# A change to a kernel

A Trainium2 kernel in raw Bass. Each change is traced through the code before it is run; then its result is given, and at the end why.

## The inputs

The reference program's inputs, by name, type and shape:

~~~text
x: float32 [32, 512, 512]
adj: int32 [512, 512]
L0_gnn_W: float32 [512, 256]
L0_gnn_a: float32 [2, 256, 1]
L1_gnn_Wq: float32 [512, 512]
L1_gnn_bq: float32 [512]
L1_gnn_Wk: float32 [512, 512]
L1_gnn_bk: float32 [512]
L1_gnn_Wv: float32 [512, 512]
L1_gnn_bv: float32 [512]
L1_gnn_Wo: float32 [512, 512]
L1_gnn_bo: float32 [512]
~~~

## The kernel

This version passes the check below. Parts that the changes do not touch are left out, as marked.

~~~python
from contextlib import ExitStack
import concourse.bass as bass
from concourse import mybir
ALU = mybir.AluOpType
ACT = mybir.ActivationFunctionType
F32 = mybir.dt.float32
F32R = mybir.dt.float32r
BF16 = mybir.dt.bfloat16
I32 = mybir.dt.int32
P = 128
HEADS = 8
EPS = 1e-5
LEAK = 0.2
MASKED = -3.0e38
HUGE = 3.0e38
HI, LO = 0, 1
PARTS = ((HI, HI), (HI, LO), (LO, HI))
FIRST_LAYER = ["D0", "D1", "D2", "D3", "V0", "V1", "V2", "q4", "k4", "V3", "q1"]
ROUND = ["k1", "O0", "O1", "O2", "O3", "q2", "k2", "W0", "D0", "W1", "D1", "W2", "D2", "W3", "D3",
         "q3", "k3", "V0", "V1", "V2", "q4", "k4", "V3", "q1"]
FIRST_ROUND = [u for u in ROUND if u[0] != "O"]
LAST_ROUND = ["k1", "O0", "O1", "O2", "O3", "q2", "k2", "W0", "W1", "W2", "W3", "q3", "k3"]
END = ["O0", "O1", "O2", "O3"]
RING0 = len(FIRST_LAYER) + len(FIRST_ROUND) - len(ROUND)
SOLO = ["A0", "B0", "A1", "B1", "A2", "B2", "A3", "B3", "N", "C0", "C1", "C2", "C3", "E0", "E1", "E2", "E3"]
NEXT_ONLY = set("ABNCDEV") | {"nbm", "pre", "red", "aexp", "lst", "lrs", "lap", "bo", "evV"}
LAST_ONLY = {"pv", "O", "yst", "yrs", "fin"}
PLAN = {
    (0, 0): ["A0", "k1"], (0, 1): ["pv", "evA1", "B0"], (0, 2): ["A1", "evB1"], (0, 3): ["B1", "O0"],
    (1, 0): ["A2", "O1", "yst0"], (1, 1): ["B2", "O2", "yst1"], (1, 2): ["A3", "O3", "yst2"],
    (1, 3): ["B3", "yst3", "yrs", "q2"],
    (2, 0): ["fin", "nbm", "N", "k2"], (2, 1): ["evA2", "pre0", "pre1", "red0", "red1"],
    (2, 2): ["aexp0", "aexp1", "C0", "evB2"], (2, 3): ["W0", "C1", "pre2", "red2", "D0"],
    (3, 0): ["aexp2", "evW0", "W1", "lst0", "C2", "pre3", "red3", "D1"],
    (3, 1): ["aexp3", "evW1", "W2", "lst1", "C3", "D2"],
    (3, 2): ["evW2", "W3", "lst2", "D3"], (3, 3): ["evW3", "lst3", "lrs", "q3"],
    (4, 0): ["lap", "k3"], (4, 1): ["E0", "evA3", "bo0"], (4, 2): ["E1", "evB3", "bo1"], (4, 3): ["E2", "bo2"],
    (5, 0): ["E3", "V0", "bo3"], (5, 1): ["V1", "evV0"], (5, 2): ["V2", "evV1"], (5, 3): ["evV2", "q4"],
    (6, 0): ["k4"], (6, 1): ["evA4"], (6, 2): ["evB4"], (6, 3): ["V3"],
    (7, 0): ["evV3"], (7, 3): ["q1"],
}
PROLOGUE = ["A0", "B0", "A1", "B1", "A2", "B2", "A3", "B3", "nbm", "N", "pre0", "pre1", "red0", "red1",
            "aexp0", "aexp1", "C0", "C1", "D0", "pre2", "red2", "aexp2", "pre3", "red3", "D1", "C2", "lst0", "aexp3",
            "C3", "lst1", "D2", "D3", "lst2", "lst3", "lrs", "weights", "lap", "E0", "bo0", "E1", "bo1",
            "E2", "bo2", "E3", "bo3", "V0", "V1", "evV0", "V2", "evV1", "evV2", "q4", "k4", "evA4", "evB4",
            "V3", "evV3", "q1"]
ENDING = ["pv", "O0", "O1", "yst0", "O2", "yst1", "O3", "yst2", "yst3", "yrs", "fin"]
class Round:
    def __init__(self, i, k, uses=ROUND, last=True, more=True, load=True):
        self.i, self.k, self.uses = i, k, uses
        self.last, self.more, self.load = last, more, load
        self.prologue = uses is FIRST_LAYER
        self.ring0 = {id(FIRST_LAYER): len(ROUND), id(FIRST_ROUND): len(FIRST_LAYER),
                      id(END): RING0 + len(LAST_ROUND) - len(ROUND)}.get(id(uses), RING0)
    def n(self, per_graph, extra):
        return self.i * (3 * per_graph) + (self.k * per_graph + extra)
    def nx(self, per_graph, extra):
        return self.n(per_graph, per_graph + extra)
    def ring(self, name, extra=0):
        return self.n(len(ROUND), self.ring0 + self.uses.index(name) + extra)
    def bank(self, name):
        return (self.ring0 + self.uses.index(name)) % 2
    def buffer(self, ahead):
        return (self.k + ahead) % 3
    def slot(self, h):
        return (HEADS * self.k + h) % 3
    def rows(self, ahead, tile):
        first = self.n(512, 512 * ahead + P * tile)
        return slice(first, first + P) if isinstance(first, int) else bass.ds(first, P)
    def pieces(self, names):
        for name in names:
            kind, index = (name[:-1], int(name[-1])) if name[-1].isdigit() else (name, 0)
            ahead = kind in NEXT_ONLY or kind in ("q", "k", "evA", "evB") and index == 4 or name == "q1"
            if (self.more or not ahead) and (self.last or kind not in LAST_ONLY):
                yield kind, index
def due(value):
    return not isinstance(value, int) or value > 0
def graph_layers(nc, x, adj, W, a, WqT, bq, WkT, bk, WvT, bv, WoT, bo, out):
    B, N, D = x.shape
    F1 = W.shape[1]
    T = N // P
    C = D // P
    DH = D // HEADS
    SCALE = float(DH) ** -0.5
    assert N == 512 and D == 512 and F1 == 256 and T == 4 and DH == 64 and B % 3 == 2 and B >= 8
    x_rows = x.rearrange("b n d -> (b n) d")
    out_rows = out.rearrange("b n d -> (b n) d")
    with ExitStack() as ctx:
        def sb(name, shape, dt=F32):
            return ctx.enter_context(nc.sbuf_tensor(name, shape, dt))
        def bank(name):
            return ctx.enter_context(nc.psum_tensor(name, [P, 512], F32))
        def sem(name):
            return ctx.enter_context(nc.semaphore(name))
# ... lines 95 to 108 left out
        tokens = [sb(f"tokens{i}", [P, T, D]) for i in range(3)]
# ... lines 110 to 132 left out
        rstd = [sb(f"rstd{i}", [P, T]) for i in range(2)]
        shift = [sb(f"shift{i}", [P, T]) for i in range(2)]
# ... lines 135 to 139 left out
        x_loaded = [sem(f"x_loaded{i}") for i in range(T)]
        y_stored = [sem(f"y_stored{i}") for i in range(T)]
# ... lines 142 to 144 left out
        w_hi, w_lo = sem("w_hi"), sem("w_lo")
        ring_mm, ring_done = sem("ring_mm"), sem("ring_done")
        solo_mm, solo_hi, solo_done = sem("solo_mm"), sem("solo_hi"), sem("solo_done")
        h_lo, terms_ready = sem("h_lo"), sem("terms_ready")
# ... lines 149 to 151 left out
        x1_ready, bo_added = sem("x1_ready"), sem("bo_added")
# ... lines 153 to 164 left out
        y_ready = sem("y_ready")
        SMALL = 6 * 16
        IDENT = 3
        prologue = Round(0, -1, FIRST_LAYER, last=False)
        end = Round(0, B, END, more=False)
        def pair_bank(R, kind, pair):
            if (kind, pair) == ("q", 1):
                return R_bank[1 - R.bank("k1")]
            return R_bank[R.bank(f"{kind}{pair}")]
        def all_rounds(eng, run):
            run(Round(0, 0, FIRST_ROUND, last=False))
            with eng.Fori(0, (B - 5) // 3) as i:
                for k in (1, 2, 3):
                    run(Round(i, k))
            run(Round(0, B - 4))
            run(Round(0, B - 3))
            run(Round(0, B - 2, load=False))
            run(Round(0, B - 1, LAST_ROUND, more=False, load=False))
        def w_stage():
            flat = prob[:, :, :].rearrange("p a b -> p (a b)")[:, 0:C * (F1 + 2)]
            return flat.rearrange("p (c f) -> p c f", c=C)
        def rows_of(h):
            return slice(DH * (h % 2), DH * (h % 2) + DH), slice(DH - DH * (h % 2), 2 * DH - DH * (h % 2))
        block = ctx.enter_context(nc.Block())
        @block.sync
        def _(sp):
            def load_tokens(R, ahead):
                for i in range(T):
                    if R.last:
                        sp.wait_ge(y_stored[i], R.n(16, 0))
                    elif not R.prologue:
                        sp.wait_ge(w_lo, 4)
                    sp.dma_start(tokens[R.buffer(ahead)][:, i, :],
                                 x_rows[R.rows(ahead, i), :]).then_inc(x_loaded[i], 16)
            def double_k(R, pair, which):
                h = 2 * pair + which
                own, other = rows_of(h)
                if which == 0:
                    sp.wait_ge(qk_lo, R.n(8, 2 * pair + 2))
                else:
                    sp.wait_ge(ring_done, R.ring(f"k{pair}", 1))
                sp.dma_start(k_st[other, R.slot(h), :, :].bitcast(F32),
                             k_st[own, R.slot(h), :, :].bitcast(F32)).then_inc(k_twice[which], 16)
            def extra(R, names):
                for kind, i in R.pieces(names):
                    if kind == "evA":
                        double_k(R, i, 0)
                    if kind == "evB":
                        double_k(R, i, 1)
                    if kind == "fin" and R.load:
                        load_tokens(R, 2)
            def run_round(R):
                if not R.last:
                    load_tokens(R, 2)
                for h in range(HEADS):
                    for t in range(T):
                        extra(R, PLAN.get((h, t), []))
            load_tokens(prologue, 1)
            sp.dma_start(w_stage()[:, :, 0:F1], W.rearrange("(c p) f -> p c f", p=P)).then_inc(w_loaded[0], 16)
            for j in range(2):
                sp.dma_start(alpha[:, j, 0:F1], a[j, :, 0].partition_broadcast(P)).then_inc(small_loaded, 16)
            sp.dma_start(bo_wide[:, :], bo.partition_broadcast(P)).then_inc(small_loaded, 16)
            for dst, src in ((bq_col, bq), (bk_col, bk), (bv_col, bv)):
                sp.dma_start(dst[:, :], src).then_inc(small_loaded, 16)
            sp.dma_start(tokens[2][:, :, :].bitcast(I32), adj.rearrange("(t p) k -> p t k", p=P)).then_inc(adj_loaded, 16)
            for j, w in enumerate((WqT, WkT, WvT, WoT)):
                if j == 0:
                    sp.wait_ge(mask_built, 2)
                else:
                    sp.wait_ge(w_lo, j)
                stage = tokens[2] if j % 2 == 0 else prob
                sp.dma_start(stage[:, :, :], w.rearrange("(c p) n -> p c n", p=P)).then_inc(w_loaded[1 + j], 16)
            load_tokens(prologue, 2)
            extra(prologue, PROLOGUE)
            all_rounds(sp, run_round)
            for i in range(T):
                sp.wait_ge(y_stored[i], 16 * B)
        @block.tensor
        def _(pe):
            def ring(R, name):
                if due(R.ring(name, -1)):
                    pe.wait_ge(ring_done, R.ring(name, -1))
                return R_bank[R.bank(name)]
            def solo(R, name):
                if due(R.nx(len(SOLO), SOLO.index(name))):
                    pe.wait_ge(solo_done, R.nx(len(SOLO), SOLO.index(name)))
            def solo_turn(src):
                for c in range(4):
                    last = pe.transpose(L_bank[:, c * P:(c + 1) * P], src[:, c * P:(c + 1) * P], ident[:, :])
                last.then_inc(solo_mm, 1)
            def project(dst, stationary, moving, done):
                todo = [(c, s, m) for c in range(C) for s, m in PARTS]
                for c, s, m in todo:
                    last = pe.matmul(dst, stationary(s, c), moving(m, c), start=(c, s, m) == todo[0],
                                     stop=(c, s, m) == todo[-1])
                last.then_inc(done, 1)
            def piece(R, kind, i):
                name = f"{kind}{i}"
                if kind == "A":
                    pe.wait_ge(x_loaded[i], R.nx(16, 16))
                    solo(R, name)
                    solo_turn(tokens[R.buffer(1)][:, i, :])
                if kind == "B":
                    solo(R, name)
                    project(L_bank[:, 0:F1 + 2], lambda s, c: turned[:, i % 2, s, c, :], lambda m, c: w0[:, m, c, :],
                            solo_mm)
                if kind == "N":
                    pe.wait_ge(nb_wide, R.nx(4, 4))
                    solo(R, kind)
                    solo_turn(n_wide[:, :])
                if kind == "C":
                    pe.wait_ge(a_exp, R.nx(4, i + 1))
                    solo(R, name)
                    solo_turn(alpha[:, i % 2, :])
                if kind == "D":
                    out_b = ring(R, name)
                    pe.wait_ge(solo_done, R.nx(len(SOLO), SOLO.index(f"C{i}") + 1))
                    project(out_b[:, 0:F1], lambda s, c: turned[:, i % 2, s, c, :], lambda m, c: h0[:, m, c, :],
                            ring_mm)
                if kind == "E":
                    pe.wait_ge(x1_ready, R.nx(4, i + 1))
                    solo(R, name)
                    solo_turn(tokens[R.buffer(1)][:, i, :])
                if kind == "weights":
                    pe.wait_ge(w_lo, 5)
                if kind in ("q", "k"):
                    if name == "q4":
                        pe.wait_ge(solo_done, R.nx(len(SOLO), len(SOLO)))
                    c0, w = (i % 4) * P, wq if kind == "q" else wk
                    project(ring(R, name)[:, :], lambda s, c: w[:, s, c, c0:c0 + P], lambda m, c: x1T[:, m, c, :],
                            ring_mm)
                if kind in ("V", "W"):
                    if kind == "V":
                        pe.wait_ge(solo_done, R.nx(len(SOLO), SOLO.index(f"E{i}") + 1))
                    c0 = 0 if kind == "V" else D // 2
                    project(ring(R, name)[:, 0:D // 2], lambda s, c: x1T[:, s, c, i * P:(i + 1) * P],
                            lambda m, c: wv[:, m, c, c0:c0 + D // 2], ring_mm)
                if kind == "O":
                    if i == 0:
                        pe.wait_ge(o_lo, R.n(4, 0))
                    project(ring(R, name)[:, :], lambda s, c: oT[:, s, c, i * P:(i + 1) * P],
                            lambda m, c: wo[:, m, c, :], ring_mm)
                if kind == "pv":
                    weigh(R, -1, 1)
            def scores(R, h, t):
                if t == 0:
                    pe.wait_ge(k_twice[h % 2], R.n(64, 16 * (h // 2 + 1)))
                if due(R.n(32, 4 * h + t - 1)):
                    pe.wait_ge(s_red, R.n(32, 4 * h + t - 1))
                for part in (HI, LO):
                    last = pe.matmul(S_bank[t % 2][:, :], q_st[:, R.slot(h), t * P:(t + 1) * P],
                                     k_st[:, R.slot(h), part, :], start=part == HI, stop=part == LO)
                last.then_inc(s_mm, 1)
# ... lines 318 to 339 left out
            def run_round(R):
                for h in range(HEADS):
                    for t in range(T):
                        turn_probs(R, h, t)
                        if h < HEADS - 1 or R.more:
                            scores(R, h + 1, t)
                        if t == 1 and h > 0:
                            weigh(R, h - 1, 1)
                        if t == 3:
                            weigh(R, h, 0)
                        for kind, i in R.pieces(PLAN.get((h, t), [])):
                            piece(R, kind, i)
            pe.wait_ge(ident_built, IDENT)
            for kind, i in prologue.pieces(PROLOGUE):
                if (kind, i) == ("B", 0):
                    pe.wait_ge(w_lo, 1)
                piece(prologue, kind, i)
            for t in range(T):
                scores(prologue, HEADS, t)
            all_rounds(pe, run_round)
# ... lines 360 to 362 left out
        def _(act):
            def split_hi(dst, src, done):
                act.activation(dst, src, ACT.Copy).then_inc(done, 1)
            def head_hi(R, pair, which):
# ... lines 367 to 370 left out
                for kind, b_col in (("q", bq_col), ("k", bk_col)):
                    ring_mm_value = R.ring("k1") if (kind, pair) == ("q", 1) else R.ring(f"{kind}{pair}", 1)
                    act.wait_ge(ring_mm, ring_mm_value)
                    dst = q_st[own, R.slot(h), :] if kind == "q" else k_st[own, R.slot(h), HI, :]
                    act.activation(dst, pair_bank(R, kind, pair)[own, :], ACT.Identity,
                                   bias=b_col[own, pair % 4:pair % 4 + 1]).then_inc(qk_hi, 1)
            def layer_apply(R, which, ahead, done):
                for j in range(T):
                    t_ap = tokens[R.buffer(ahead)][:, j, :]
                    act.activation(t_ap, t_ap, ACT.Identity, bias=shift[which][:, j:j + 1],
                                   scale=rstd[which][:, j:j + 1]).then_inc(done, 1)
            def piece(R, kind, i):
                name = f"{kind}{i}"
                if kind in ("A", "C"):
                    act.wait_ge(solo_mm, R.nx(len(SOLO), SOLO.index(name) + 1))
                    if name in ("A2", "A3"):
                        act.wait_ge(solo_mm, R.nx(len(SOLO), SOLO.index(f"B{i - 2}") + 1))
                    if name in ("C2", "C3"):
                        act.wait_ge(ring_mm, R.ring(f"D{i - 2}", 1))
                    split_hi(turned[:, i % 2, HI, :, :], L_bank[:, :].rearrange("p (c t) -> p c t", c=C), solo_hi)
                if kind == "B":
                    act.wait_ge(solo_mm, R.nx(len(SOLO), SOLO.index(name) + 1))
                    split_hi(h0[:, HI, i, :], L_bank[:, 0:F1], solo_hi)
                if kind == "pre":
                    if i == 0:
                        act.wait_ge(solo_done, R.nx(len(SOLO), SOLO.index("N") + 1))
                    if i >= 2:
                        act.wait_ge(solo_mm, R.nx(len(SOLO), SOLO.index(f"C{i - 2}") + 1))
                    act.activation(alpha[:, i % 2, :], n_wide[:, :], ACT.Identity,
                                   bias=terms[:, i, 0:1]).then_inc(a_pre, 1)
                if kind == "aexp":
                    act.wait_ge(a_red, R.nx(4, i + 1))
                    act.activation(alpha[:, i % 2, :], alpha[:, i % 2, :], ACT.Exp, bias=a_negmax[:, i:i + 1],
                                   scale=-1.0, accum_out=a_sum[:, i:i + 1]).then_inc(a_exp, 1)
                if kind == "lap":
                    act.wait_ge(ln_pool[0], R.nx(2, 2))
                    layer_apply(R, 0, 1, x1_ready)
                if kind == "E":
                    act.wait_ge(solo_mm, R.nx(len(SOLO), SOLO.index(name) + 1))
                    if i == 0 and not R.prologue:
                        act.wait_ge(ring_mm, R.ring("k3", 1))
                    split_hi(x1T[:, HI, :, i * P:(i + 1) * P], L_bank[:, :].rearrange("p (c t) -> p c t", c=C), solo_hi)
                if kind == "weights":
                    for j, w in enumerate((wq, wk, wv, wo)):
                        act.wait_ge(w_loaded[1 + j], 16)
                        stage = tokens[2] if j % 2 == 0 else prob
                        split_hi(w[:, HI, :, :], stage[:, :, :], w_hi)
                if kind == "evA":
                    head_hi(R, i, 0)
                if kind == "evB":
                    head_hi(R, i, 1)
                if kind in ("evV", "evW"):
                    v, h0_ = kind[-1], 0 if kind == "evV" else HEADS // 2
                    act.wait_ge(ring_mm, R.ring(f"{v}{i}", 1))
                    if i == 0:
                        if due(R.n(8, h0_ or 0)) and not R.prologue:
                            act.wait_ge(pv_mm[1], R.n(8, 4) if kind == "evV" else R.n(8, 0))
                    split_hi(v_st[:, i, h0_:h0_ + HEADS // 2, 0:DH],
                             R_bank[R.bank(f"{v}{i}")][:, 0:D // 2].rearrange("p (h d) -> p h d", d=DH), v_hi)
                if kind == "pv":
                    head_lows(R, -1)
                    pair_hi(R, -1)
                if kind == "fin":
                    act.wait_ge(ln_pool[1], R.n(2, 0))
                    layer_apply(R, 1, -1, y_ready)
                    for j in range(T):
                        act.wait_ge(y_ready, R.n(4, j - 3))
                        act.dma_start(out_rows[R.rows(-1, j), :], tokens[R.buffer(-1)][:, j, :]).then_inc(y_stored[j], 16)
            def exps(R, h, t):
                act.wait_ge(s_red, R.n(32, 4 * h + t + 1))
                act.activation(prob[:, t, :], prob[:, t, :], ACT.Exp, bias=negmax[:, t:t + 1], scale=-1.0,
                               accum_out=psum_row[:, t:t + 1]).then_inc(p_exp, 1)
# ... lines 443 to 455 left out
            def pair_hi(R, pair):
                if pair == 0 and R.last:
                    act.wait_ge(ring_mm, R.ring("O3", 1))
                act.wait_ge(o_sum, R.n(8, 2 * pair + 2))
                split_hi(oT[:, HI, pair % 4, :], o_pair[:, :], o_hi)
# ... lines 461 to 473 left out
            act.wait_ge(wa_done, 2 * C)
            split_hi(w0[:, HI, :, :], w_stage(), w_hi)
            act.wait_ge(small_loaded, SMALL)
            for kind, i in prologue.pieces(PROLOGUE):
                piece(prologue, kind, i)
            for t in range(T):
                exps(prologue, HEADS, t)
            all_rounds(act, run_round)
# ... lines 482 to 484 left out
        def _(dve):
            def gate(i):
                dve.memset(gate_dve[:, i:i + 1], 0.0)
            def split_lo(dst, src, hi, done):
                dve.tensor_tensor(dst, src, hi.bitcast(F32), ALU.subtract).then_inc(done, 1)
            def layer_stats(which, count, i, t_ap):
                dve.bn_stats(stats[which][:, i, :], t_ap).then_inc(ln_dve[which], 1)
                dve.wait_ge(ln_dve[which], count(2 * i + 1))
                gate(which * T + i)
                dve.bn_aggr(meanvar[which][:, i, :], stats[which][:, i, :]).then_inc(ln_dve[which], 1)
# ... lines 495 to 500 left out
            def head_lo(R, pair, which):
                h = 2 * pair + which
                own, other = rows_of(h)
                for j, (kind, b_col) in enumerate((("q", bq_col), ("k", bk_col))):
# ... lines 505 to 507 left out
                    dve.scalar_tensor_tensor(out=dst, in0=pair_bank(R, kind, pair)[own, :],
                                             scalar=b_col[own, pair % 4:pair % 4 + 1], in1=hi.bitcast(F32),
                                             op0=ALU.add, op1=ALU.subtract).then_inc(qk_lo if which == 0 else ring_done, 1)
            def solo_hi_count(R, name):
                return R.nx(len(SOLO) - 1, len([u for u in SOLO[:SOLO.index(name) + 1] if u != "N"]))
            def piece(R, kind, i):
                name = f"{kind}{i}"
                if kind in ("A", "C"):
                    if kind == "C":
                        dve.wait_ge(a_exp, R.nx(4, i + 1))
                        dve.reciprocal(a_rsum[:, i:i + 1], a_sum[:, i:i + 1]).then_inc(a_inv, 1)
                    dve.wait_ge(solo_hi, solo_hi_count(R, name))
                    split_lo(turned[:, i % 2, LO, :, :], L_bank[:, :].rearrange("p (c t) -> p c t", c=C),
                             turned[:, i % 2, HI, :, :], solo_done)
                if kind == "B":
                    dve.wait_ge(solo_hi, solo_hi_count(R, name))
                    split_lo(h0[:, LO, i, :], L_bank[:, 0:F1], h0[:, HI, i, :], h_lo)
                    dve.tensor_copy(terms[:, i, :], L_bank[:, F1:F1 + 2]).then_inc(terms_ready, 1)
                    t_ap = tokens[R.buffer(1)][:, i, F1:D]
                    dve.tensor_tensor(t_ap, L_bank[:, 0:F1], t_ap, ALU.add).then_inc(solo_done, 1)
                if kind == "N":
                    dve.wait_ge(solo_mm, R.nx(len(SOLO), SOLO.index("N") + 1))
                    dve.tensor_copy(n_wide[:, :], L_bank[:, :]).then_inc(solo_done, 1)
                if kind == "red":
                    al = alpha[:, i % 2, :]
                    dve.wait_ge(a_pre, R.nx(4, i + 1))
                    dve.scalar_tensor_tensor(out=al, in0=al, scalar=LEAK, in1=al, op0=ALU.mult,
                                             op1=ALU.max).then_inc(a_leaky, 1)
                    dve.wait_ge(a_leaky, R.nx(4, i + 1))
                    gate(2 * T + i)
                    dve.tensor_tensor_reduce(al, al, mask[:, i, :], -1.0, HUGE, ALU.add, ALU.min,
                                             a_negmax[:, i:i + 1]).then_inc(a_red, 1)
                if kind == "lst":
                    out_name, t_ap = f"D{i}", tokens[R.buffer(1)][:, i, 0:F1]
                    dve.wait_ge(a_inv, R.nx(4, i + 1))
                    dve.wait_ge(ring_mm, R.ring(out_name, 1))
                    dve.scalar_tensor_tensor(out=t_ap, in0=R_bank[R.bank(out_name)][:, 0:F1],
                                             scalar=a_rsum[:, i:i + 1], in1=t_ap, op0=ALU.mult,
                                             op1=ALU.add).then_inc(ring_done, 1)
                    dve.wait_ge(ring_done, R.ring(f"D{i}", 1))
                    layer_stats(0, lambda c: R.nx(10, c), i, tokens[R.buffer(1)][:, i, :])
                if kind == "lrs":
                    layer_scales(0, lambda c: R.nx(10, c))
# ... lines 551 to 568 left out
                             v_st[:, i, h0_:h0_ + HEADS // 2, 0:DH], ring_done)
                if kind == "pv":
                    head_sum(R, -1)
                if kind == "yst":
                    out_name, t_ap = f"O{i}", tokens[R.buffer(-1)][:, i, :]
                    dve.wait_ge(bo_added, R.n(4, i - 3))
                    dve.wait_ge(ring_mm, R.ring(out_name, 1))
                    dve.tensor_tensor(t_ap, R_bank[R.bank(out_name)][:, :], t_ap, ALU.add).then_inc(ring_done, 1)
                    dve.wait_ge(ring_done, R.ring(f"O{i}", 1))
                    layer_stats(1, lambda c: R.n(10, c - 10), i, tokens[R.buffer(-1)][:, i, :])
                if kind == "yrs":
                    layer_scales(1, lambda c: R.n(10, c - 10))
            def reduce_scores(R, h, t, unit_before=None):
                if due(R.n(32, 4 * (h - 1) + t + 1)) and not R.prologue:
                    dve.wait_ge(t_mm, R.n(32, 4 * (h - 1) + t + 1))
                dve.wait_ge(s_mm, R.n(32, 4 * h + t + 1))
                if unit_before is not None:
                    invert_sums(R, *unit_before)
                dve.tensor_tensor_reduce(prob[:, t, :], S_bank[t % 2][:, :], mask[:, t, :], -SCALE, HUGE, ALU.add,
                                         ALU.min, negmax[:, t:t + 1]).then_inc(s_red, 1)
            def invert_sums(R, h, t):
                dve.wait_ge(p_exp, R.n(32, 4 * h + t + 1))
                dve.reciprocal(rsum[:, t:t + 1], psum_row[:, t:t + 1]).then_inc(p_inv, 1)
# ... lines 592 to 596 left out
            def head_sum(R, h):
                own, _ = rows_of(h)
                dve.wait_ge(o_lows, R.n(8, h + 1))
                dve.tensor_tensor(o_pair[own, :], O_bank[0:DH, :], o_pair[own, :], ALU.add).then_inc(o_sum, 1)
# ... lines 601 to 619 left out
            for j in range(2):
                for c in range(C):
                    if j + c > 0:
                        dve.wait_ge(wa_done, j * C + c)
                    dve.tensor_tensor_reduce(n_wide[:, 0:F1], w_stage()[:, c, 0:F1], alpha[:, j, 0:F1], 1.0, 0.0,
                                             ALU.mult, ALU.add, w_stage()[:, c, F1 + j:F1 + j + 1]).then_inc(wa_done, 1)
            dve.wait_ge(w_hi, 1)
            split_lo(w0[:, LO, :, :], w_stage(), w0[:, HI, :, :], w_lo)
            for kind, i in prologue.pieces(PROLOGUE):
                piece(prologue, kind, i)
            for t in range(T):
                reduce_scores(prologue, HEADS, t)
                invert_sums(prologue, HEADS, t)
# ... lines 633 to 636 left out
        def _(pool):
            def normalise(R, h, t):
                pool.wait_ge(p_inv, R.n(32, 4 * h + t + 1))
                pool.tensor_tensor(prob[:, t, :], prob[:, t, :], rsum[:, t:t + 1].to_broadcast([P, N]),
                                   ALU.mult).then_inc(p_norm, 1)
            def scales(which, full, half):
                pool.wait_ge(ln_dve[which], full)
                pool.tensor_tensor(rstd[which][:, :], var_eps[which][:, :], minus_half[:, :],
                                   ALU.pow).then_inc(ln_pool[which], 1)
                pool.wait_ge(ln_pool[which], half)
                pool.tensor_tensor(shift[which][:, :], neg_mean[which][:, :], rstd[which][:, :],
                                   ALU.mult).then_inc(ln_pool[which], 1)
            def pair_lo(R, pair):
                pool.wait_ge(o_hi, R.n(4, pair + 1))
                pool.tensor_tensor(oT[:, LO, pair % 4, :], o_pair[:, :], oT[:, HI, pair % 4, :].bitcast(F32),
                                   ALU.subtract).then_inc(o_lo, 1)
            def piece(R, kind, i):
                if kind == "nbm":
                    pool.wait_ge(terms_ready, R.nx(4, 4))
                    for j in range(T):
                        pool.tensor_tensor(n_wide[:, j * P:(j + 1) * P], terms[:, j, 1:2].to_broadcast([P, P]),
                                           zero[:, :].to_broadcast([P, P]), ALU.add).then_inc(nb_wide, 1)
                if kind == "lrs":
                    scales(0, R.nx(10, 10), R.nx(2, 1))
                if kind == "yrs":
                    scales(1, R.n(10, 0), R.n(2, -1))
                if kind == "bo":
                    pool.wait_ge(solo_mm, R.nx(len(SOLO), SOLO.index(f"E{i}") + 1))
                    t_ap = tokens[R.buffer(1)][:, i, :]
                    pool.tensor_tensor(t_ap, t_ap, bo_wide[:, :], ALU.add).then_inc(bo_added, 1)
                if kind == "pv":
                    pair_lo(R, -1)
# ... lines 669 to 680 left out
            pool.memset(ident[:, :], 0.0).then_inc(ident_built, 1)
            pool.wait_ge(ident_built, 2)
            pool.affine_select(out=ident[:, :], in_=ident[:, :], compare_op=ALU.not_equal, fill=1.0, base=0,
                               pattern=[[-1, P]], channel_multiplier=1).then_inc(ident_built, 1)
            pool.wait_ge(small_loaded, SMALL)
            pool.wait_ge(mask_built, 1)
            for kind, i in prologue.pieces(PROLOGUE):
                piece(prologue, kind, i)
            for t in range(T):
                normalise(prologue, HEADS, t)
            all_rounds(pool, run_round)
            for kind, i in end.pieces(ENDING):
                piece(end, kind, i)
def kernel(x, adj, L0_gnn_W, L0_gnn_a, L1_gnn_Wq, L1_gnn_bq, L1_gnn_Wk, L1_gnn_bk, L1_gnn_Wv, L1_gnn_bv,
# ... lines 695 to 709 left out
    args = [nc.dram_tensor(name, v.shape, mybir.dt.from_np(v.dtype), kind="ExternalInput").ap()
            for name, v in arrays.items()]
    out = nc.dram_tensor("out", arrays["x"].shape, F32, kind="ExternalOutput").ap()
# ... lines 713 to 716 left out
~~~

## The check

Each version is built for the chip and then run in the instruction-level simulator with its race detector on. The run must end, and the outputs must be finite and agree with the reference within bounds. A version can fail by a data race, a semaphore race, a deadlock, NaN or inf, wrong values, a read of memory that it has not written, or a refusal by the build. The simulator fills memory that was never written with NaN and refuses most reads of bytes that still belong to an earlier tile.

## Change 1, to the kernel above

~~~diff
--- before.py
+++ after.py
@@ -15,36 +15,59 @@
 HUGE = 3.0e38
 HI, LO = 0, 1
 PARTS = ((HI, HI), (HI, LO), (LO, HI))
-FIRST_LAYER = ["D0", "D1", "D2", "D3", "V0", "V1", "V2", "q4", "k4", "V3", "q1"]
-ROUND = ["k1", "O0", "O1", "O2", "O3", "q2", "k2", "W0", "D0", "W1", "D1", "W2", "D2", "W3", "D3",
-         "q3", "k3", "V0", "V1", "V2", "q4", "k4", "V3", "q1"]
+FIRST_LAYER = ["D0", "D1", "D2", "D3", "V0", "V1", "V2", "V3", "q4", "k4", "q1"]
+ROUND = ["k1", "O0", "O1", "O2", "O3", "q2", "k2", "D0", "D1", "W0", "W1", "W2", "W3", "D2", "D3",
+         "q3", "k3", "V0", "V1", "V2", "V3", "q4", "k4", "q1"]
 FIRST_ROUND = [u for u in ROUND if u[0] != "O"]
 LAST_ROUND = ["k1", "O0", "O1", "O2", "O3", "q2", "k2", "W0", "W1", "W2", "W3", "q3", "k3"]
 END = ["O0", "O1", "O2", "O3"]
 RING0 = len(FIRST_LAYER) + len(FIRST_ROUND) - len(ROUND)
 SOLO = ["A0", "B0", "A1", "B1", "A2", "B2", "A3", "B3", "N", "C0", "C1", "C2", "C3", "E0", "E1", "E2", "E3"]
-NEXT_ONLY = set("ABNCDEV") | {"nbm", "pre", "red", "aexp", "lst", "lrs", "lap", "bo", "evV"}
-LAST_ONLY = {"pv", "O", "yst", "yrs", "fin"}
+SECOND_ONLY = set("AB") | {"nbm", "ld"}
+NEXT_ONLY = set("NCDEV") | {"pre", "red", "aexp", "evD", "lst", "lrs", "lap", "bo", "evV"}
+LAST_ONLY = {"pv", "O", "evO", "yst", "yrs", "fin"}
 PLAN = {
-    (0, 0): ["A0", "k1"], (0, 1): ["pv", "evA1", "B0"], (0, 2): ["A1", "evB1"], (0, 3): ["B1", "O0"],
-    (1, 0): ["A2", "O1", "yst0"], (1, 1): ["B2", "O2", "yst1"], (1, 2): ["A3", "O3", "yst2"],
-    (1, 3): ["B3", "yst3", "yrs", "q2"],
-    (2, 0): ["fin", "nbm", "N", "k2"], (2, 1): ["evA2", "pre0", "pre1", "red0", "red1"],
-    (2, 2): ["aexp0", "aexp1", "C0", "evB2"], (2, 3): ["W0", "C1", "pre2", "red2", "D0"],
-    (3, 0): ["aexp2", "evW0", "W1", "lst0", "C2", "pre3", "red3", "D1"],
-    (3, 1): ["aexp3", "evW1", "W2", "lst1", "C3", "D2"],
-    (3, 2): ["evW2", "W3", "lst2", "D3"], (3, 3): ["evW3", "lst3", "lrs", "q3"],
-    (4, 0): ["lap", "k3"], (4, 1): ["E0", "evA3", "bo0"], (4, 2): ["E1", "evB3", "bo1"], (4, 3): ["E2", "bo2"],
-    (5, 0): ["E3", "V0", "bo3"], (5, 1): ["V1", "evV0"], (5, 2): ["V2", "evV1"], (5, 3): ["evV2", "q4"],
-    (6, 0): ["k4"], (6, 1): ["evA4"], (6, 2): ["evB4"], (6, 3): ["V3"],
-    (7, 0): ["evV3"], (7, 3): ["q1"],
+    (0, 0): ["k1"],
+    (0, 1): ["N", "pv", "evA1"],
+    (0, 2): ["evB1", "pre0", "pre1"],
+    (0, 3): ["O0", "red0", "evO0"],
+    (1, 0): ["aexp0", "O1", "red1", "evO1"],
+    (1, 1): ["C0", "aexp1", "O2", "evO2"],
+    (1, 2): ["C1", "O3", "evO3", "pre2", "yst0"],
+    (1, 3): ["q2", "pre3", "red2", "yst1"],
+    (2, 0): ["aexp2", "k2", "red3", "yst2"],
+    (2, 1): ["aexp3", "evA2"],
+    (2, 2): ["evB2", "yst3", "yrs"],
+    (2, 3): ["D0", "D1", "fin0", "evD0", "evD1"],
+    (3, 0): ["C2", "W0", "W1", "fin1", "evW0", "evW1", "lst0"],
+    (3, 1): ["C3", "W2", "W3", "fin2", "evW2", "evW3"],
+    (3, 2): ["D2", "D3", "fin3", "evD2", "evD3", "lst1"],
+    (3, 3): ["q3", "lst2", "lst3", "lrs", "ld0"],
+    (4, 0): ["k3", "ld1"],
+    (4, 1): ["evA3", "lap0"],
+    (4, 2): ["E0", "lap1", "evB3", "ld2"],
+    (4, 3): ["E1", "lap2", "lap3", "ld3"],
+    (5, 0): ["V0", "E2", "evV0", "bo0"],
+    (5, 1): ["V1", "E3", "evV1", "bo1"],
+    (5, 2): ["V2", "V3", "A0", "evV2", "evV3", "bo2"],
+    (5, 3): ["q4", "B0", "bo3"],
+    (6, 0): ["k4", "A1"],
+    (6, 1): ["B1", "evA4"],
+    (6, 2): ["A2", "evB4"],
+    (6, 3): ["B2"],
+    (7, 0): ["A3"],
+    (7, 1): ["B3"],
+    (7, 2): ["nbm"],
+    (7, 3): ["q1"],
 }
-PROLOGUE = ["A0", "B0", "A1", "B1", "A2", "B2", "A3", "B3", "nbm", "N", "pre0", "pre1", "red0", "red1",
-            "aexp0", "aexp1", "C0", "C1", "D0", "pre2", "red2", "aexp2", "pre3", "red3", "D1", "C2", "lst0", "aexp3",
-            "C3", "lst1", "D2", "D3", "lst2", "lst3", "lrs", "weights", "lap", "E0", "bo0", "E1", "bo1",
-            "E2", "bo2", "E3", "bo3", "V0", "V1", "evV0", "V2", "evV1", "evV2", "q4", "k4", "evA4", "evB4",
-            "V3", "evV3", "q1"]
-ENDING = ["pv", "O0", "O1", "yst0", "O2", "yst1", "O3", "yst2", "yst3", "yrs", "fin"]
+START = ["A0", "B0", "A1", "B1", "A2", "B2", "A3", "B3", "nbm"]
+PROLOGUE = ["N", "pre0", "pre1", "red0", "red1", "aexp0", "aexp1", "C0", "C1", "D0", "pre2", "red2", "aexp2",
+            "pre3", "red3", "D1", "evD0", "C2", "evD1", "aexp3", "C3", "lst0", "lst1", "D2", "D3", "evD2", "evD3",
+            "lst2", "lst3", "lrs", "weights", "lap0", "E0", "lap1", "E1", "lap2", "E2", "lap3", "E3",
+            "bo0", "bo1", "bo2", "bo3", "V0", "V1", "evV0", "V2", "evV1", "V3", "evV2", "q4", "evV3", "k4",
+            "evA4", "evB4", "A0", "B0", "A1", "B1", "A2", "B2", "A3", "B3", "nbm", "q1"]
+ENDING = ["pv", "O0", "O1", "evO0", "O2", "yst0", "evO1", "O3", "yst1", "evO2", "evO3", "yst2", "yst3", "yrs",
+          "fin0", "fin1", "fin2", "fin3"]
 class Round:
     def __init__(self, i, k, uses=ROUND, last=True, more=True, load=True):
         self.i, self.k, self.uses = i, k, uses
@@ -56,6 +79,8 @@
         return self.i * (3 * per_graph) + (self.k * per_graph + extra)
     def nx(self, per_graph, extra):
         return self.n(per_graph, per_graph + extra)
+    def n2(self, per_graph, extra):
+        return self.n(per_graph, 2 * per_graph + extra)
     def ring(self, name, extra=0):
         return self.n(len(ROUND), self.ring0 + self.uses.index(name) + extra)
     def bank(self, name):
@@ -71,7 +96,8 @@
         for name in names:
             kind, index = (name[:-1], int(name[-1])) if name[-1].isdigit() else (name, 0)
             ahead = kind in NEXT_ONLY or kind in ("q", "k", "evA", "evB") and index == 4 or name == "q1"
-            if (self.more or not ahead) and (self.last or kind not in LAST_ONLY):
+            if ((self.more or not ahead) and (self.last or kind not in LAST_ONLY)
+                    and (self.load or kind not in SECOND_ONLY)):
                 yield kind, index
 def due(value):
     return not isinstance(value, int) or value > 0
@@ -165,12 +191,16 @@
         y_ready = sem("y_ready")
         SMALL = 6 * 16
         IDENT = 3
+        start = Round(0, -2, FIRST_LAYER, last=False)
         prologue = Round(0, -1, FIRST_LAYER, last=False)
-        end = Round(0, B, END, more=False)
+        end = Round(0, B, END, more=False, load=False)
         def pair_bank(R, kind, pair):
             if (kind, pair) == ("q", 1):
                 return R_bank[1 - R.bank("k1")]
             return R_bank[R.bank(f"{kind}{pair}")]
+        def solo_count(R, name, plus=1):
+            n = R.n2 if name[0] in "AB" else R.nx
+            return n(len(SOLO), SOLO.index(name) + plus)
         def all_rounds(eng, run):
             run(Round(0, 0, FIRST_ROUND, last=False))
             with eng.Fori(0, (B - 5) // 3) as i:
@@ -188,14 +218,12 @@
         block = ctx.enter_context(nc.Block())
         @block.sync
         def _(sp):
-            def load_tokens(R, ahead):
-                for i in range(T):
-                    if R.last:
-                        sp.wait_ge(y_stored[i], R.n(16, 0))
-                    elif not R.prologue:
-                        sp.wait_ge(w_lo, 4)
-                    sp.dma_start(tokens[R.buffer(ahead)][:, i, :],
-                                 x_rows[R.rows(ahead, i), :]).then_inc(x_loaded[i], 16)
+            def load_tokens(R, i):
+                if R.last:
+                    sp.wait_ge(y_stored[i], R.n(16, 0))
+                elif R.k == 0:
+                    sp.wait_ge(w_lo, 4)
+                sp.dma_start(tokens[R.buffer(2)][:, i, :], x_rows[R.rows(2, i), :]).then_inc(x_loaded[i], 16)
             def double_k(R, pair, which):
                 h = 2 * pair + which
                 own, other = rows_of(h)
@@ -211,15 +239,18 @@
                         double_k(R, i, 0)
                     if kind == "evB":
                         double_k(R, i, 1)
-                    if kind == "fin" and R.load:
-                        load_tokens(R, 2)
+                    if kind == "fin":
+                        sp.wait_ge(y_ready, R.n(4, i - 3))
+                        sp.dma_start(out_rows[R.rows(-1, i), :],
+                                     tokens[R.buffer(-1)][:, i, :]).then_inc(y_stored[i], 16)
+                    if kind == "ld":
+                        load_tokens(R, i)
             def run_round(R):
-                if not R.last:
-                    load_tokens(R, 2)
                 for h in range(HEADS):
                     for t in range(T):
                         extra(R, PLAN.get((h, t), []))
-            load_tokens(prologue, 1)
+            for i in range(T):
+                load_tokens(start, i)
             sp.dma_start(w_stage()[:, :, 0:F1], W.rearrange("(c p) f -> p c f", p=P)).then_inc(w_loaded[0], 16)
             for j in range(2):
                 sp.dma_start(alpha[:, j, 0:F1], a[j, :, 0].partition_broadcast(P)).then_inc(small_loaded, 16)
@@ -234,9 +265,11 @@
                     sp.wait_ge(w_lo, j)
                 stage = tokens[2] if j % 2 == 0 else prob
                 sp.dma_start(stage[:, :, :], w.rearrange("(c p) n -> p c n", p=P)).then_inc(w_loaded[1 + j], 16)
-            load_tokens(prologue, 2)
+            for i in range(T):
+                load_tokens(prologue, i)
             extra(prologue, PROLOGUE)
             all_rounds(sp, run_round)
+            extra(end, ENDING)
             for i in range(T):
                 sp.wait_ge(y_stored[i], 16 * B)
         @block.tensor
@@ -246,8 +279,8 @@
                     pe.wait_ge(ring_done, R.ring(name, -1))
                 return R_bank[R.bank(name)]
             def solo(R, name):
-                if due(R.nx(len(SOLO), SOLO.index(name))):
-                    pe.wait_ge(solo_done, R.nx(len(SOLO), SOLO.index(name)))
+                if due(solo_count(R, name, 0)):
+                    pe.wait_ge(solo_done, solo_count(R, name, 0))
             def solo_turn(src):
                 for c in range(4):
                     last = pe.transpose(L_bank[:, c * P:(c + 1) * P], src[:, c * P:(c + 1) * P], ident[:, :])
@@ -261,9 +294,9 @@
             def piece(R, kind, i):
                 name = f"{kind}{i}"
                 if kind == "A":
-                    pe.wait_ge(x_loaded[i], R.nx(16, 16))
+                    pe.wait_ge(x_loaded[i], R.n2(16, 16))
                     solo(R, name)
-                    solo_turn(tokens[R.buffer(1)][:, i, :])
+                    solo_turn(tokens[R.buffer(2)][:, i, :])
                 if kind == "B":
                     solo(R, name)
                     project(L_bank[:, 0:F1 + 2], lambda s, c: turned[:, i % 2, s, c, :], lambda m, c: w0[:, m, c, :],
@@ -278,7 +311,7 @@
                     solo_turn(alpha[:, i % 2, :])
                 if kind == "D":
                     out_b = ring(R, name)
-                    pe.wait_ge(solo_done, R.nx(len(SOLO), SOLO.index(f"C{i}") + 1))
+                    pe.wait_ge(solo_done, solo_count(R, f"C{i}"))
                     project(out_b[:, 0:F1], lambda s, c: turned[:, i % 2, s, c, :], lambda m, c: h0[:, m, c, :],
                             ring_mm)
                 if kind == "E":
@@ -295,7 +328,7 @@
                             ring_mm)
                 if kind in ("V", "W"):
                     if kind == "V":
-                        pe.wait_ge(solo_done, R.nx(len(SOLO), SOLO.index(f"E{i}") + 1))
+                        pe.wait_ge(solo_done, solo_count(R, f"E{i}"))
                     c0 = 0 if kind == "V" else D // 2
                     project(ring(R, name)[:, 0:D // 2], lambda s, c: x1T[:, s, c, i * P:(i + 1) * P],
                             lambda m, c: wv[:, m, c, c0:c0 + D // 2], ring_mm)
@@ -350,9 +383,11 @@
                         for kind, i in R.pieces(PLAN.get((h, t), [])):
                             piece(R, kind, i)
             pe.wait_ge(ident_built, IDENT)
-            for kind, i in prologue.pieces(PROLOGUE):
+            for kind, i in start.pieces(START):
                 if (kind, i) == ("B", 0):
                     pe.wait_ge(w_lo, 1)
+                piece(start, kind, i)
+            for kind, i in prologue.pieces(PROLOGUE):
                 piece(prologue, kind, i)
             for t in range(T):
                 scores(prologue, HEADS, t)
@@ -374,28 +409,27 @@
                     dst = q_st[own, R.slot(h), :] if kind == "q" else k_st[own, R.slot(h), HI, :]
                     act.activation(dst, pair_bank(R, kind, pair)[own, :], ACT.Identity,
                                    bias=b_col[own, pair % 4:pair % 4 + 1]).then_inc(qk_hi, 1)
-            def layer_apply(R, which, ahead, done):
-                for j in range(T):
-                    t_ap = tokens[R.buffer(ahead)][:, j, :]
-                    act.activation(t_ap, t_ap, ACT.Identity, bias=shift[which][:, j:j + 1],
-                                   scale=rstd[which][:, j:j + 1]).then_inc(done, 1)
+            def layer_apply(R, which, ahead, i, done):
+                t_ap = tokens[R.buffer(ahead)][:, i, :]
+                act.activation(t_ap, t_ap, ACT.Identity, bias=shift[which][:, i:i + 1],
+                               scale=rstd[which][:, i:i + 1]).then_inc(done, 1)
             def piece(R, kind, i):
                 name = f"{kind}{i}"
                 if kind in ("A", "C"):
-                    act.wait_ge(solo_mm, R.nx(len(SOLO), SOLO.index(name) + 1))
+                    act.wait_ge(solo_mm, solo_count(R, name))
                     if name in ("A2", "A3"):
-                        act.wait_ge(solo_mm, R.nx(len(SOLO), SOLO.index(f"B{i - 2}") + 1))
+                        act.wait_ge(solo_mm, solo_count(R, f"B{i - 2}"))
                     if name in ("C2", "C3"):
                         act.wait_ge(ring_mm, R.ring(f"D{i - 2}", 1))
                     split_hi(turned[:, i % 2, HI, :, :], L_bank[:, :].rearrange("p (c t) -> p c t", c=C), solo_hi)
                 if kind == "B":
-                    act.wait_ge(solo_mm, R.nx(len(SOLO), SOLO.index(name) + 1))
+                    act.wait_ge(solo_mm, solo_count(R, name))
                     split_hi(h0[:, HI, i, :], L_bank[:, 0:F1], solo_hi)
                 if kind == "pre":
                     if i == 0:
-                        act.wait_ge(solo_done, R.nx(len(SOLO), SOLO.index("N") + 1))
+                        act.wait_ge(solo_done, solo_count(R, "N"))
                     if i >= 2:
-                        act.wait_ge(solo_mm, R.nx(len(SOLO), SOLO.index(f"C{i - 2}") + 1))
+                        act.wait_ge(solo_mm, solo_count(R, f"C{i - 2}"))
                     act.activation(alpha[:, i % 2, :], n_wide[:, :], ACT.Identity,
                                    bias=terms[:, i, 0:1]).then_inc(a_pre, 1)
                 if kind == "aexp":
@@ -404,9 +438,9 @@
                                    scale=-1.0, accum_out=a_sum[:, i:i + 1]).then_inc(a_exp, 1)
                 if kind == "lap":
                     act.wait_ge(ln_pool[0], R.nx(2, 2))
-                    layer_apply(R, 0, 1, x1_ready)
+                    layer_apply(R, 0, 1, i, x1_ready)
                 if kind == "E":
-                    act.wait_ge(solo_mm, R.nx(len(SOLO), SOLO.index(name) + 1))
+                    act.wait_ge(solo_mm, solo_count(R, name))
                     if i == 0 and not R.prologue:
                         act.wait_ge(ring_mm, R.ring("k3", 1))
                     split_hi(x1T[:, HI, :, i * P:(i + 1) * P], L_bank[:, :].rearrange("p (c t) -> p c t", c=C), solo_hi)
@@ -432,10 +466,7 @@
                     pair_hi(R, -1)
                 if kind == "fin":
                     act.wait_ge(ln_pool[1], R.n(2, 0))
-                    layer_apply(R, 1, -1, y_ready)
-                    for j in range(T):
-                        act.wait_ge(y_ready, R.n(4, j - 3))
-                        act.dma_start(out_rows[R.rows(-1, j), :], tokens[R.buffer(-1)][:, j, :]).then_inc(y_stored[j], 16)
+                    layer_apply(R, 1, -1, i, y_ready)
             def exps(R, h, t):
                 act.wait_ge(s_red, R.n(32, 4 * h + t + 1))
                 act.activation(prob[:, t, :], prob[:, t, :], ACT.Exp, bias=negmax[:, t:t + 1], scale=-1.0,
@@ -474,8 +505,9 @@
             act.wait_ge(wa_done, 2 * C)
             split_hi(w0[:, HI, :, :], w_stage(), w_hi)
             act.wait_ge(small_loaded, SMALL)
-            for kind, i in prologue.pieces(PROLOGUE):
-                piece(prologue, kind, i)
+            for R, pieces in ((start, START), (prologue, PROLOGUE)):
+                for kind, i in R.pieces(pieces):
+                    piece(R, kind, i)
             for t in range(T):
                 exps(prologue, HEADS, t)
             all_rounds(act, run_round)
@@ -509,7 +541,8 @@
                                              scalar=b_col[own, pair % 4:pair % 4 + 1], in1=hi.bitcast(F32),
                                              op0=ALU.add, op1=ALU.subtract).then_inc(qk_lo if which == 0 else ring_done, 1)
             def solo_hi_count(R, name):
-                return R.nx(len(SOLO) - 1, len([u for u in SOLO[:SOLO.index(name) + 1] if u != "N"]))
+                n = R.n2 if name[0] in "AB" else R.nx
+                return n(len(SOLO) - 1, len([u for u in SOLO[:SOLO.index(name) + 1] if u != "N"]))
             def piece(R, kind, i):
                 name = f"{kind}{i}"
                 if kind in ("A", "C"):
@@ -523,10 +556,10 @@
                     dve.wait_ge(solo_hi, solo_hi_count(R, name))
                     split_lo(h0[:, LO, i, :], L_bank[:, 0:F1], h0[:, HI, i, :], h_lo)
                     dve.tensor_copy(terms[:, i, :], L_bank[:, F1:F1 + 2]).then_inc(terms_ready, 1)
-                    t_ap = tokens[R.buffer(1)][:, i, F1:D]
+                    t_ap = tokens[R.buffer(2)][:, i, F1:D]
                     dve.tensor_tensor(t_ap, L_bank[:, 0:F1], t_ap, ALU.add).then_inc(solo_done, 1)
                 if kind == "N":
-                    dve.wait_ge(solo_mm, R.nx(len(SOLO), SOLO.index("N") + 1))
+                    dve.wait_ge(solo_mm, solo_count(R, "N"))
                     dve.tensor_copy(n_wide[:, :], L_bank[:, :]).then_inc(solo_done, 1)
                 if kind == "red":
                     al = alpha[:, i % 2, :]
@@ -537,13 +570,14 @@
                     gate(2 * T + i)
                     dve.tensor_tensor_reduce(al, al, mask[:, i, :], -1.0, HUGE, ALU.add, ALU.min,
                                              a_negmax[:, i:i + 1]).then_inc(a_red, 1)
-                if kind == "lst":
+                if kind == "evD":
                     out_name, t_ap = f"D{i}", tokens[R.buffer(1)][:, i, 0:F1]
                     dve.wait_ge(a_inv, R.nx(4, i + 1))
                     dve.wait_ge(ring_mm, R.ring(out_name, 1))
                     dve.scalar_tensor_tensor(out=t_ap, in0=R_bank[R.bank(out_name)][:, 0:F1],
                                              scalar=a_rsum[:, i:i + 1], in1=t_ap, op0=ALU.mult,
                                              op1=ALU.add).then_inc(ring_done, 1)
+                if kind == "lst":
                     dve.wait_ge(ring_done, R.ring(f"D{i}", 1))
                     layer_stats(0, lambda c: R.nx(10, c), i, tokens[R.buffer(1)][:, i, :])
                 if kind == "lrs":
@@ -569,11 +603,12 @@
                              v_st[:, i, h0_:h0_ + HEADS // 2, 0:DH], ring_done)
                 if kind == "pv":
                     head_sum(R, -1)
-                if kind == "yst":
+                if kind == "evO":
                     out_name, t_ap = f"O{i}", tokens[R.buffer(-1)][:, i, :]
                     dve.wait_ge(bo_added, R.n(4, i - 3))
                     dve.wait_ge(ring_mm, R.ring(out_name, 1))
                     dve.tensor_tensor(t_ap, R_bank[R.bank(out_name)][:, :], t_ap, ALU.add).then_inc(ring_done, 1)
+                if kind == "yst":
                     dve.wait_ge(ring_done, R.ring(f"O{i}", 1))
                     layer_stats(1, lambda c: R.n(10, c - 10), i, tokens[R.buffer(-1)][:, i, :])
                 if kind == "yrs":
@@ -625,8 +660,9 @@
                                              ALU.mult, ALU.add, w_stage()[:, c, F1 + j:F1 + j + 1]).then_inc(wa_done, 1)
             dve.wait_ge(w_hi, 1)
             split_lo(w0[:, LO, :, :], w_stage(), w0[:, HI, :, :], w_lo)
-            for kind, i in prologue.pieces(PROLOGUE):
-                piece(prologue, kind, i)
+            for R, pieces in ((start, START), (prologue, PROLOGUE)):
+                for kind, i in R.pieces(pieces):
+                    piece(R, kind, i)
             for t in range(T):
                 reduce_scores(prologue, HEADS, t)
                 invert_sums(prologue, HEADS, t)
@@ -652,7 +688,7 @@
                                    ALU.subtract).then_inc(o_lo, 1)
             def piece(R, kind, i):
                 if kind == "nbm":
-                    pool.wait_ge(terms_ready, R.nx(4, 4))
+                    pool.wait_ge(terms_ready, R.n2(4, 4))
                     for j in range(T):
                         pool.tensor_tensor(n_wide[:, j * P:(j + 1) * P], terms[:, j, 1:2].to_broadcast([P, P]),
                                            zero[:, :].to_broadcast([P, P]), ALU.add).then_inc(nb_wide, 1)
@@ -661,7 +697,7 @@
                 if kind == "yrs":
                     scales(1, R.n(10, 0), R.n(2, -1))
                 if kind == "bo":
-                    pool.wait_ge(solo_mm, R.nx(len(SOLO), SOLO.index(f"E{i}") + 1))
+                    pool.wait_ge(solo_mm, solo_count(R, f"E{i}"))
                     t_ap = tokens[R.buffer(1)][:, i, :]
                     pool.tensor_tensor(t_ap, t_ap, bo_wide[:, :], ALU.add).then_inc(bo_added, 1)
                 if kind == "pv":
@@ -684,8 +720,9 @@
                                pattern=[[-1, P]], channel_multiplier=1).then_inc(ident_built, 1)
             pool.wait_ge(small_loaded, SMALL)
             pool.wait_ge(mask_built, 1)
-            for kind, i in prologue.pieces(PROLOGUE):
-                piece(prologue, kind, i)
+            for R, pieces in ((start, START), (prologue, PROLOGUE)):
+                for kind, i in R.pieces(pieces):
+                    piece(R, kind, i)
             for t in range(T):
                 normalise(prologue, HEADS, t)
             all_rounds(pool, run_round)
~~~

### Trace

1. The diff, in its order.
   - Ring lists: `FIRST_LAYER` and `ROUND` are reordered (D0, D1, W0..W3, D2, D3; V3 before q4), touching R_bank, ring_mm and ring_done.
   - `SECOND_ONLY`, `evD` and `evO` appear. `PLAN`, `START`, `PROLOGUE` and `ENDING` are rewritten. A, B and nbm now work for graph k+2.
   - `n2`, `solo_count`, `start` and the `load` filter are added: solo_mm, solo_hi, solo_done, terms_ready.
   - SP: `load_tokens` goes tile by tile as `ld`; output stores move from ScalarE to SP (x_loaded, y_stored, y_ready).
   - PE, ScalarE, VectorE, GpSimd: A and B use `R.buffer(2)`; `layer_apply` is split per tile; evacuation is split from `lst` and `yst`.

2. Do the new solo counts match execution? There are 17 uses per graph. START has k=-2, so A0 counts `n2` = 0+0+1 = 1 and B3 is 8. PROLOGUE has k=-1: N is `nx` = 0+8+1 = 9 and E3 is 17; then A0 of graph 1 is `n2` = 17+1 = 18 and B3 is 25. Round 0: N is 17+9 = 26. Round B-2 has `load=False`, so A and B vanish while N, C, E of graph B-1 remain, ending at 17B. `solo_hi_count` leaves out N, giving 16 per graph by the same rule. PE order in PLAN is N(0,1), C0(1,1), C1(1,2), C2(3,0), C3(3,1), E0(4,2), E1(4,3), E2(5,0), E3(5,1), A0(5,2) through B3(7,1), so the counts line up.

3. Ring order. PE issues k1, O0..O3, q2, k2, D0, D1, W0..W3, D2, D3, q3, k3, V0..V3, q4, k4, q1, equal to `ROUND`. VectorE evacuates evB1(0,2), evO0(0,3), evO1, evO2, evO3(1,2), evB2(2,2), evD0, evD1(2,3), evW0, evW1(3,0), evW2, evW3(3,1), evD2, evD3(3,2), evB3(4,2), evV0(5,0), evV1, evV2, evV3(5,2), evB4(6,2). That is the same order.
   Lengths stay 11, 24 and 20, so RING0 is 7. Round 0 starts at 11 and round 1 at 24+7 = 31 = 11+20. Parity for q1 against k1 is 10 against 11, as `pair_bank` assumes.

4. Can the ring stall? D0 needs q2 evacuated, and evB2 is at (2,2). W0 needs evD0 (2,3), W1 evD1. W2 needs evW0 (3,0), D2 evW2 (3,1), q3 evD2 (3,2), k3 evD3. V0 needs q3 (evB3 at (4,2)), V2 evV0, V3 evV1, q4 evV2, k4 evV3. Each release is in an earlier slot. In the prologue D1 needs value 0, D2 needs 1 from evD0, and evD0 follows only C0, C1 and red pieces on VectorE. It moves.

5. Does the attention chain of the first layer stall? ScalarE: pre0, pre1(0,2); aexp0(1,0); C0, aexp1(1,1); C1, pre2(1,2); pre3(1,3); aexp2(2,0); aexp3(2,1). VectorE: red0(0,3), red1(1,0), red2(1,3), red3(2,0). pre2 waits for C0's transpose and pre3 for C1's, both earlier. `act.wait_ge(ring_mm, R.ring("D0", 1))` for C2 at (3,0) has D0 at (2,3). No wait points forward.

6. Is `turned` overwritten early? C2 waits for D0, C3 for D1. A0 at (5,2) fills side 0, whose last reader is D2; A0's own solo_mm follows D2 on PE, where matmuls complete in program order. A1 and D3 pair likewise, and A2, A3 wait for B0, B1. C0 of the next round takes side 0 after B2. Covered.

7. Are h0, terms and n_wide still needed when graph k+2 arrives? h0 of graph k+1 is last read by D3 (3,2); B0's solo_mm at (5,3) is later. terms are read by pre3 at (1,3), before x1_ready, which gates E and hence A. nbm waits `terms_ready` at n2(4,4): 4 in START, 8 in PROLOGUE, 12 in round 0. That count needs B3, past all pre reads of n_wide through the same chain. N at round k waits nb_wide 4(k+2), exactly graph k+1's total. These overlaps are ordered.

8. Token buffers. START: rows -1024+1024 = 0, buffer 0. PROLOGUE: rows 512, buffer 1. Round 0: graph 2 into buffer 2 after w_lo 4, the count after the third big weight, the last one staged in tokens[2]. Round 1: graph 3 into buffer 0, after `y_stored[i]` 16, which fin_i of round 1 raises for graph 0. fin0..3 sit at (2,3)..(3,2), ld0 at (3,3). A waits x_loaded 16(k+3), right for graph k+2. The last load is in round B-3, graph B-1.

9. Could two loads in flight share x_loaded[i] and let A pass early? Graph 1's load comes after SP waits w_lo 3, reached inside `weights`, after START has consumed graph 0. Graph 2's load comes after double_k for pair 2 in round 0, whose ring_done follows the prologue's A3 on PE. Later loads follow one full round behind the previous A. The Trainium skill's DMA page warns about shared counts; here each wait has only its own increments outstanding.

10. Stores on SP. `sp.wait_ge(y_ready, R.n(4, i - 3))`: k=1, i=0 gives 1; k=B, i=3 gives 4B. ScalarE increments once per `fin`, in tile order. `extra(end, ENDING)` supplies the last four stores. Rounds without ld have no intermediate y_stored wait, and the final wait is the full 16B. SP blocking on y_stored before evA3 depends only on DMAs already issued.

11. Second-layer inputs. E_i needs x1_ready i+1: lap0(4,1) before E0(4,2), lap1 before E1(4,3), lap2 and lap3 before E2. ScalarE meets E0 after lap0, E1 after lap1. E0 overwrites x1T only after k3, which is after the W pieces and q3. V0(5,0) needs E0; V3(5,2) needs E3(5,1). evV0 waits pv_mm[1] at n(8,4), raised by weigh(3,1) at (4,1).

12. Statistics split: `lst` waits ring_done past D_i, `yst` past O_i, so the read after the separate evacuation has its wait. ln_dve counts stay at 10 per graph in order 0..3. yrs(2,2) precedes fin0(2,3). a_inv precedes each evD. oT pair 0 is still guarded by O3, at (1,2) as before.

13. ENDING: O2 needs evO0 and O3 needs evO1, both reachable. The engines' omitted ending loops, head_lo, layer_scales and the slot order inside the omitted run_round functions cannot be checked; v_hi keeps its order of W0..3 then V0..3.

14. Weighing: no fault was found. The riskiest new access is the early A/B of graph k+2 writing turned, h0 and a token buffer just freed by a store; `R.n2` with solo_mm and the `y_stored[i]` wait in `load_tokens` close it. The forecast is a pass, with residual doubt over the omitted lines.

Verdict before the run: it passes the check (chance of passing: 85 in 100).

### Result

The version passed the check.

## Why change 1 passed

A near version deadlocked:

~~~text
DeadlockException: Deadlock detected!
simulate(): machine quiescent with 5 timeline(s) still parked — deadlock:
  The program has branches, so an instruction said to be still to come may never run.
  Core 0: SP is stuck at I-547 (EventSemaphore, just after kernel.py:234): y_stored0 (Sem104) is 496 and must be >= 512. Everything found on this core that adds to it has run; SP I-534 (DMACopy, kernel.py:244) is the last in program order.
  Core 0: ACT is stuck at I-16695 (EventSemaphore, just after kernel.py:413): barrier_Pool_Activation_PE_DVE_SP_release (Sem97) is 0 and must be >= 1. PL I-16704 (EventSemaphore) would add 4, but comes 1 instruction after I-16703, where PL is stuck.
[cut]
~~~

From that version to this one:

~~~diff
--- before.py
+++ after.py
@@ -270,4 +270,5 @@
             extra(prologue, PROLOGUE)
             all_rounds(sp, run_round)
+            extra(end, ENDING)
             for i in range(T):
                 sp.wait_ge(y_stored[i], 16 * B)
~~~

The change moves every output store from ScalarE to SP. ScalarE's `fin` now only applies the norm and raises `y_ready`. SP's `fin` waits `y_ready`, then stores with `.then_inc(y_stored[i], 16)`.

Any `fin` list that an engine other than SP walks therefore needs a matching walk on SP. Rounds 1 to B-1 store graphs 0 to B-2 through `PLAN`. Graph B-1's stores belong to `ENDING`, and SP reaches them only through `extra(end, ENDING)`. SP then waits `sp.wait_ge(y_stored[i], 16 * B)`.

The near version lacks exactly that line. Its message shows `y_stored0` at 496 with 512 required. The wait is 16·B, so B is 32, and 496 is 31 stores of 16, one short. The message adds that everything found that adds to the semaphore has run. The deciding rule comes from the code and the message: a wait cannot be met when the program holds fewer increments than it asks for. ACT, parked at the closing barrier, is a consequence.

In the kernel before the change ScalarE issued the stores itself inside `fin`, so SP had no ending to walk. In the passing version k=B makes `rows(-1, i)` graph B-1, and the `y_ready` waits run up to 4B. The `ld` waits need no ending pass, because rounds B-2 and B-1 load nothing.

The trace in hindsight. The forecast was right. Step 10 decided it: it says `extra(end, ENDING)` "supplies the last four stores", the line whose absence deadlocks the near version.

Step 4 is false in "evD0 follows only C0, C1 and red pieces on VectorE": the N copy and START's A and B pieces also precede it. No stall follows.

Step 9 is false in "Later loads follow one full round behind the previous A": A0 at (5,2) to the next ld0 at (3,3) is 25 of 32 slots, and A3 at (7,0) to ld3 at (4,3) is 23.

Step 11's pv_mm count and step 12's ln_dve total rest partly on left-out lines, as do the endings that step 13 left open. The pass settles these for the simulator only; nothing was run on a chip.

To carry over. When a store and its semaphore increment move to another engine's queue, check that the new engine walks every piece list that holds them, the ending included, and count its increments against the final wait.
